# Ordering of the Pool engine's last mask-building instructions at the end of the projection block

A Trainium2 kernel in raw Bass, reviewed for correctness before it was run.

## The reference

~~~python
import numpy as np
import jax
import jax.numpy as jnp
def _softmax(x, axis=-1):
    return jax.nn.softmax(x, axis=axis)
def _gelu(x):
    return jax.nn.gelu(x, approximate=True)
def _silu(x):
    return jax.nn.silu(x)
def _sigmoid(x):
    return jax.nn.sigmoid(x)
def _layernorm(x, axis=-1, eps=1e-05):
    m = jnp.mean(x, axis=axis, keepdims=True)
    v = jnp.var(x, axis=axis, keepdims=True)
    return (x - m) / jnp.sqrt(v + eps)
def _scatter_add(tgt, idx, src, axis=0):
    return tgt.at[idx].add(src)
def _segment_sum(src, seg, n):
    return jax.ops.segment_sum(src, seg, n)
kernel_name = 'mk_prb_d1_jaxref_r4_77c99b'
def setup_inputs(seed: int=0):
    np.random.seed(seed)
    _w = jnp.asarray
    def _L0_attn_setup():
        import jax, jax.numpy as jnp
        import numpy as np
        B, N, D = (2, 512, 256)
        H, WS = (16, 128)
        DH = D // H
        HALF = WS // 2
        key = jax.random.key(seed)
        ks = jax.random.split(key, 5)
        return {'x': jax.random.normal(ks[0], (B, N, D), dtype=jnp.float32), 'Wqkv': jax.random.normal(ks[1], (D, 3 * D), dtype=jnp.float32) * 0.02, 'bqkv': jax.random.normal(ks[2], (3 * D,), dtype=jnp.float32) * 0.02, 'Wout': jax.random.normal(ks[3], (D, D), dtype=jnp.float32) * 0.02, 'bout': jax.random.normal(ks[4], (D,), dtype=jnp.float32) * 0.02}
    _L0_attn_in = _L0_attn_setup()
    def _L0_ffn_setup():
        import jax, jax.numpy as jnp
        import numpy as np
        NEG_INF = -1e+30
        def _moe_forward(x, router_w, router_b, w1, b1, w2, b2, top_k=2):
            B, S, D = x.shape
            E = router_w.shape[1]
            logits = jnp.einsum('bsd,de->bse', x, router_w) + router_b
            top_vals, top_idx = jax.lax.top_k(logits, top_k)
            keep = jax.nn.one_hot(top_idx, E, dtype=logits.dtype).sum(-2) > 0
            sparse_logits = jnp.where(keep, logits, NEG_INF)
            gating = jax.nn.softmax(sparse_logits, axis=-1)
            xf = x.reshape(-1, D)
            gf = gating.reshape(-1, E)
            h = jax.nn.relu(jnp.einsum('td,edh->eth', xf, w1) + b1[:, None, :])
            y = jnp.einsum('eth,ehd->etd', h, w2) + b2[:, None, :]
            out = jnp.einsum('etd,te->td', y, gf)
            return out.reshape(B, S, D)
        key = jax.random.key(seed)
        ks = jax.random.split(key, 5)
        B, S, D, E, H = (2, 512, 256, 8, 1024)
        scale = 0.02
        return {'x': jax.random.normal(ks[0], (B, S, D), dtype=jnp.float32), 'router_w': jax.random.normal(ks[1], (D, E), dtype=jnp.float32) * scale, 'router_b': jnp.zeros((E,), dtype=jnp.float32), 'w1': jax.random.normal(ks[2], (E, D, H), dtype=jnp.float32) * scale, 'b1': jnp.zeros((E, H), dtype=jnp.float32), 'w2': jax.random.normal(ks[3], (E, H, D), dtype=jnp.float32) * scale, 'b2': jnp.zeros((E, D), dtype=jnp.float32)}
    _L0_ffn_in = _L0_ffn_setup()
    _d = {'L0_attn_x': _L0_attn_in['x'], 'L0_attn_Wqkv': _L0_attn_in['Wqkv'], 'L0_attn_bqkv': _L0_attn_in['bqkv'], 'L0_attn_Wout': _L0_attn_in['Wout'], 'L0_attn_bout': _L0_attn_in['bout'], 'L0_ffn_router_w': _L0_ffn_in['router_w'], 'L0_ffn_router_b': _L0_ffn_in['router_b'], 'L0_ffn_w1': _L0_ffn_in['w1'], 'L0_ffn_b1': _L0_ffn_in['b1'], 'L0_ffn_w2': _L0_ffn_in['w2'], 'L0_ffn_b2': _L0_ffn_in['b2']}
    _x0 = _d['L0_attn_x']
    _d['L0_attn_x'] = jax.random.normal(jax.random.fold_in(jax.random.key(seed), 1), (8, 512, 256), dtype=_x0.dtype)
    del _x0
    return _d
def reference(L0_attn_x, L0_attn_Wqkv, L0_attn_bqkv, L0_attn_Wout, L0_attn_bout, L0_ffn_router_w, L0_ffn_router_b, L0_ffn_w1, L0_ffn_b1, L0_ffn_w2, L0_ffn_b2):
    def _L0_attn_ref(x, Wqkv, bqkv, Wout, bout):
        import jax, jax.numpy as jnp
        import numpy as np
        B, N, D = (2, 512, 256)
        H, WS = (16, 128)
        DH = D // H
        HALF = WS // 2
        b, n, d = x.shape
        scale = DH ** (-0.5)
        qkv = x @ Wqkv + bqkv
        q, k, v = jnp.split(qkv, 3, axis=-1)
        def heads(t):
            return t.reshape(b, n, H, DH).transpose(0, 2, 1, 3)
        q, k, v = (heads(q), heads(k), heads(v))
        scores = jnp.einsum('bhid,bhjd->bhij', q, k) * scale
        idx = jnp.arange(n)
        band = jnp.abs(idx[:, None] - idx[None, :]) <= HALF
        neg = jnp.asarray(jnp.finfo(scores.dtype).min, scores.dtype)
        scores = jnp.where(band[None, None], scores, neg)
        attn = jax.nn.softmax(scores, axis=-1)
        out = jnp.einsum('bhij,bhjd->bhid', attn, v)
        out = out.transpose(0, 2, 1, 3).reshape(b, n, d)
        return out @ Wout + bout
    def _L0_ffn_ref(x, router_w, router_b, w1, b1, w2, b2):
        import jax, jax.numpy as jnp
        import numpy as np
        NEG_INF = -1e+30
        def _moe_forward(x, router_w, router_b, w1, b1, w2, b2, top_k=2):
            B, S, D = x.shape
            E = router_w.shape[1]
            logits = jnp.einsum('bsd,de->bse', x, router_w) + router_b
            top_vals, top_idx = jax.lax.top_k(logits, top_k)
            keep = jax.nn.one_hot(top_idx, E, dtype=logits.dtype).sum(-2) > 0
            sparse_logits = jnp.where(keep, logits, NEG_INF)
            gating = jax.nn.softmax(sparse_logits, axis=-1)
            xf = x.reshape(-1, D)
            gf = gating.reshape(-1, E)
            h = jax.nn.relu(jnp.einsum('td,edh->eth', xf, w1) + b1[:, None, :])
            y = jnp.einsum('eth,ehd->etd', h, w2) + b2[:, None, :]
            out = jnp.einsum('etd,te->td', y, gf)
            return out.reshape(B, S, D)
        return _moe_forward(x, router_w, router_b, w1, b1, w2, b2, top_k=2)
    x = L0_attn_x
    xn = _layernorm(x, axis=-1)
    x = x + _L0_attn_ref(xn, L0_attn_Wqkv, L0_attn_bqkv, L0_attn_Wout, L0_attn_bout) + _L0_ffn_ref(xn, L0_ffn_router_w, L0_ffn_router_b, L0_ffn_w1, L0_ffn_b1, L0_ffn_w2, L0_ffn_b2)
    return x
_drawn_inputs = setup_inputs
def setup_inputs(seed=0):
    import zlib
    import numpy as np
    out = dict(_drawn_inputs(seed))
    spreads = {'L0_ffn_router_b': (0.0, 0.303), 'L0_ffn_b1': (0.0, 0.537), 'L0_ffn_b2': (0.0, 0.1)}
    factors = {'L0_attn_Wqkv': 6.085, 'L0_attn_bqkv': 7.665, 'L0_attn_Wout': 5.009, 'L0_attn_bout': 2.933}
    for name, (base, spread) in spreads.items():
        noise = np.random.default_rng([zlib.crc32(name.encode()), seed]).standard_normal(out[name].shape)
        drawn = base * np.exp(spread * noise) if base else spread * noise
        out[name] = jnp.asarray(drawn.astype(out[name].dtype))
    for name, factor in factors.items():
        out[name] = (out[name] * factor).astype(out[name].dtype)
    return out
~~~

## The kernel before

This version failed with a data race:

~~~text
RaceCondition: Serialization hazard (Pool instruction with Q7 core 4 reading SBUF partitions 64-79 then Pool instruction with Q7 core 0 reading SBUF partitions 64-79): the earlier instruction is Pool instruction #25 and engine Pool is only synchronized with Pool instructions through #24 when the current instruction issues; two Q7 cores both reading, or both writing, the same 16 SBUF partitions at the same time can corrupt data and hang the Pool engine (seen on trn2 hardware). Make the Pool engine wait for the earlier instruction's completion before it issues the current one.
Earlier instruction:
I-293 :  PL TensorScalarAffineSelect out=[dt.float32@band_set:[[256, 128], [1, 256]]] in=[R[Pool_val_2137108966_294], dt.float32@band_set:[[256, 128], [1, 256]]] base=128 pattern=[[-1, 256]] channel_multiplier=1 compare_op=AluOpType.is_ge fill_value=nan 
Current instruction:
I-296 :  PL TensorCopy out=[dt.float32@edge_set+8192:[[128, 64], [1, 128]]] in=[dt.float32@weights_qkv_set+2105600:[[32768, 64], [1, 128]]] 
~~~

Parts that the change does not touch are left out, as marked.

~~~python
import math
from contextlib import ExitStack
import concourse.bass as bass
from concourse import mybir
from concourse.alu_op_type import AluOpType as ALU
F32 = mybir.dt.float32
F32R = mybir.dt.float32r
I32 = mybir.dt.int32
U32 = mybir.dt.uint32
ACT = mybir.ActivationFunctionType
AX = mybir.AxisListType.X
P = 128
B, N, D = 8, 512, 256
T = B * N
H, DH = 16, 16
HALF = 64
E, F = 8, 1024
DC = D // P
FC = F // P
TB = N // P
NT = T // P
HC = P // DH
ROWS = 2 * P
STEPS = (2 * T + E * (ROWS - 1)) // ROWS
RING = 3
assert STEPS % RING == 0
SLOTS = STEPS * ROWS
HT = SLOTS // P
EPS = 1e-5
GP = 2
GROUPS = H // (2 * GP)
STACK = 12 * 16
WIDE = 3 * D + 2 * E
QW = N + HALF
QK_SPLIT = 4 * 2 * DC * N
SCALE = -DH ** -0.5
FAR = 3.0e38
ds = bass.ds
class Shared:
    def __init__(self, inputs):
        self.x, self.Wqkv, self.bqkv, self.bqk_cols = (inputs[n] for n in ("x", "Wqkv", "bqkv", "bqk_cols"))
        self.Wout, self.bout = inputs["Wout"], inputs["bout"]
        self.router_w, self.router_b = inputs["router_w"], inputs["router_b"]
        self.w1, self.b1_cols, self.w2, self.b2 = (inputs[n] for n in ("w1", "b1_cols", "w2", "b2"))
START = 1
def start(eng, sems):
    for sem in sems:
        eng.sem_inc(sem, START)
def load_stack(sp, g, b, n):
    q_st, k_st = g.q_heads, g.k_st
    src, c = (b, n * 2 * GP // HC) if n < GROUPS else (b + 1, 0)
    a, ring = n * GP % (HC // 2), n % 2
    for h in range(2):
        for at, q, k in ((0, g.hi_rows, g.hi_rows), (1, g.hi_rows, g.lo_rows), (2, g.lo_rows, g.hi_rows)):
            rows = slice(h * HALF + at * DH, h * HALF + (at + 1) * DH)
            sp.dma_start(q_st[rows, ring, :, h].bitcast(F32),
                         q[ds(src, 1), 0, c, h, :, a:a + GP].rearrange("b r a n -> (b r) a n")
                         ).then_inc(g.s_stack[ring], 16)
            sp.dma_start(k_st[rows, ring].bitcast(F32),
                         k[ds(src, 1), 1, c, h, :, a:a + GP].rearrange("b r a n -> (b r) a n")
                         ).then_inc(g.s_stack[ring], 16)
def norm_project(nc, g):
    with ExitStack() as ctx:
        def sb(name, shape, dt=F32):
            return ctx.enter_context(nc.sbuf_tensor(name, shape, dt))
        by = {"sp": [], "pool": [], "v": [], "act": [], "pe": []}
        def sem(name, engine):
            by[engine].append(ctx.enter_context(nc.semaphore(name)))
            return by[engine][-1]
        ps = ctx.enter_context(nc.psum_tensor("ps_project", [P, 8, 512], F32))
        w_raw = sb("w_raw", [P, DC, 3 * D])
        w_hi = sb("w_hi", [P, DC, WIDE], F32R)
        w_lo = sb("w_lo", [P, DC, 3 * D], F32R)
        rw_raw = sb("rw_raw", [P, DC, E])
        rb = sb("rb", [P, E])
        b_qk = sb("b_qk", [P, 2 * DC])
        b_s = sb("b_qk_scaled", [P, 2 * DC])
        x = g.pool[:, g.spare:g.spare + 2 * TB * D].rearrange("p (r t d) -> p r t d", r=2, t=TB)
        xn = g.pool[:, g.spare + 2 * TB * D:g.spare + 4 * TB * D].rearrange("p (r t d) -> p r t d", r=2, t=TB)
        stats = sb("stats", [P, TB, 6])
        mv = sb("mv", [P, TB, 2])
        var = sb("var", [P, TB])
        root = sb("root", [P, TB])
        rough = sb("rough", [P, TB])
        newton = sb("newton", [P, TB])
        rstd = sb("rstd", [P, TB])
        shift = sb("shift", [P, TB])
        xt_hi = sb("xt_hi", [P, 2, DC, N], F32R)
        xt_lo = sb("xt_lo", [P, 2, DC, N], F32R)
        lg = sb("lg", [P, TB, E])
        s_w = sem("s_w", "sp")
        s_whi = sem("s_whi", "act")
        s_wlo = sem("s_wlo", "v")
        s_ident = sem("s_ident", "pool")
        s_zero = sem("s_zero", "pool")
        s_const = sem("s_const", "pool")
        s_table = sem("s_table", "sp")
        s_x = sem("s_x", "sp")
        s_dve = sem("s_dve", "v")
        s_stats = sem("s_stats", "v")
        s_var = sem("s_var", "v")
        s_root = sem("s_root", "act")
        s_rstd = sem("s_rstd", "v")
        s_xn = sem("s_xn", "act")
        s_xnout = sem("s_xnout", "sp")
        s_tr = sem("s_tr", "pe")
        s_hi = sem("s_hi", "act")
        s_lo = sem("s_lo", "v")
        s_lglo = sem("s_lglo", "v")
        s_lgout = sem("s_lgout", "v")
        s_qk = sem("s_qk", "pe")
        s_qkhi = sem("s_qkhi", "act")
        s_bq = sem("s_bq", "act")
        s_qklo = sem("s_qklo", "v")
        s_qkstore = sem("s_qkstore", "sp")
        s_v = sem("s_v", "pe")
        s_vhi = sem("s_vhi", "act")
        s_vlo = sem("s_vlo", "v")
        bank_t, bank_qk, bank_v = (0, 1), (2, 3), 4
        qk_hi = g.pool[:, 0:2 * 2 * DC * N].rearrange("p (r m n) -> p r m n", r=2, m=2 * DC)
        qk_lo = g.pool[:, 2 * 2 * DC * N:4 * 2 * DC * N].rearrange("p (r m n) -> p r m n", r=2, m=2 * DC)
        x_rows = g.x.rearrange("b (t p) d -> b p t d", p=P)
        xn_rows = g.xn_dram.rearrange("(b t p) d -> b p t d", t=TB, p=P)
        QK0 = START + 1
        def more(b, ahead):
            return not isinstance(b, int) or b + ahead < B
        def each_batch(eng, batch):
            with eng.Fori(0, B // 2 - 1) as pair:
                for par in range(2):
                    batch(2 * pair + par, par)
            for par in range(2):
                batch(B - 2 + par, par)
        def v_tiles(n):
            return ps[:, bank_v + 2 * n:bank_v + 2 * n + 2, 0:D].rearrange("p t (c d) -> p t c d", c=DC)
        with nc.Block() as block:
            @block.sync
            def _(sp):
                start(sp, by["sp"])
                start(sp, g.s_stack)
                sp.sem_inc(s_qkstore, 64)
                def load(b, par):
                    sp.dma_start(x[:, par], x_rows[ds(b, 1)].rearrange("b p t d -> (b p) t d")
                                 ).then_inc(s_x, 16)
                load(0, 0)
                sp.dma_start(w_raw[:], g.Wqkv.rearrange("(c p) n -> p c n", p=P)).then_inc(s_w, 16)
                sp.dma_start(rw_raw[:], g.router_w.rearrange("(c p) e -> p c e", p=P)).then_inc(s_w, 16)
                sp.dma_start(rb[:], g.router_b.partition_broadcast(P)).then_inc(s_w, 16)
                sp.dma_start(b_qk[:], g.bqk_cols).then_inc(s_w, 16)
                sp.wait_ge(s_x, 16 + START)
                load(1, 1)
                def batch(b, par):
                    if more(b, 2):
                        sp.wait_ge(s_x, 16 * b + 32 + START)
                        sp.sem_inc(g.tick, 1)
                    sp.wait_ge(s_xn, b + 1 + START)
                    sp.sem_inc(g.tick, 1)
                    if more(b, 2):
                        load(b + 2, par)
                    sp.wait_ge(s_xnout, 16 * b + START)
                    sp.sem_inc(g.tick, 1)
                    sp.dma_start(xn_rows[ds(b, 1)].rearrange("b p t d -> (b p) t d"),
                                 xn[:, par]).then_inc(s_xnout, 16)
                    for half in range(2):
                        m = slice(half * DC, (half + 1) * DC)
                        sp.wait_ge(s_qklo, 4 * b + DC * half + DC + QK0)
                        sp.sem_inc(g.tick, 1)
                        for split, of in ((g.hi_dram, qk_hi), (g.lo_dram, qk_lo)):
                            sp.dma_start(split[ds(b, 1), m].rearrange("b m p n -> (b p) m n"),
                                         of[:, par, m]).then_inc(s_qkstore, 16)
                with sp.Fori(0, B // 2 - 2) as pair:
                    for par in range(2):
                        batch(2 * pair + par, par)
                sp.wait_ge(s_qkstore, 64 * (B - 4) + 64 + START)
                sp.wait_ge(s_zero, 3 + START)
                sp.dma_start(g.table_dram.rearrange("(p h) w -> p h w", p=P), g.plain.bitcast(F32)
                             ).then_inc(s_table, 16)
                batch(B - 4, 0)
                load_stack(sp, g, 0, 0)
                batch(B - 3, 1)
                load_stack(sp, g, 0, 1)
                batch(B - 2, 0)
                batch(B - 1, 1)
                sp.wait_ge(s_table, 16 + START)
                sp.wait_ge(s_xnout, 16 * B + START)
                sp.wait_ge(s_qkstore, 64 * B + 64 + START)
            @block.gpsimd
            def _(pool):
                start(pool, by["pool"])
                pool.memset(g.ident[:], 0.0).then_inc(s_ident, 1)
                pool.wait_ge(s_ident, 1 + START)
                pool.affine_select(out=g.ident[:], in_=g.ident[:], compare_op=ALU.not_equal, fill=1.0,
                                   base=0, pattern=[[-1, P]], channel_multiplier=1).then_inc(s_ident, 1)
                pool.memset(g.q_st[:].bitcast(F32), 0.0).then_inc(s_zero, 1)
                pool.memset(g.k_st[:].rearrange("p r a n -> p (r a n)").bitcast(F32), 0.0).then_inc(s_zero, 1)
                pool.memset(g.plain[:, :, 1], 0)
                pool.iota(g.plain[:, :, 0], [[0, HT]], base=T, channel_multiplier=0).then_inc(s_zero, 1)
                pool.memset(g.v_m[:].rearrange("p r h t d -> p (r h t d)").bitcast(F32), 0.0)
                pool.memset(g.band[:], 0.0)
                pool.memset(g.edge[:], 0.0)
                pool.memset(g.late, 0.0)
                pool.memset(g.ones, 1.0)
                pool.memset(g.before, 1.0).then_inc(s_const, 1)
                pool.wait_ge(s_const, 1 + START)
                pool.affine_select(out=g.band[:], in_=g.band[:], compare_op=ALU.is_ge, fill=FAR, base=0,
                                   pattern=[[1, 2 * P]], channel_multiplier=-1).then_inc(s_const, 1)
                pool.affine_select(out=g.edge[:], in_=g.edge[:], compare_op=ALU.is_ge, fill=FAR, base=0,
                                   pattern=[[1, P]], channel_multiplier=-1)
                pool.affine_select(out=g.late, in_=g.late, compare_op=ALU.is_ge, fill=FAR, base=0,
                                   pattern=[[-1, P]], channel_multiplier=1)
                pool.affine_select(out=g.before, in_=g.before, compare_op=ALU.is_gt, fill=0.0, base=0,
                                   pattern=[[1, P]], channel_multiplier=-1)
                pool.iota(g.expert_rank, [[-1, E]], base=E, channel_multiplier=0,
                          allow_small_or_imprecise_dtypes=True)
                pool.iota(g.step_iota, [[1, STEPS]], base=0, channel_multiplier=0,
                          allow_small_or_imprecise_dtypes=True)
                pool.iota(g.token, [[P, NT]], base=0, channel_multiplier=1,
                          allow_small_or_imprecise_dtypes=True).then_inc(s_const, 1)
                pool.wait_ge(s_const, 3 + START)
                pool.affine_select(out=g.band[:], in_=g.band[:], compare_op=ALU.is_ge, fill=FAR, base=2 * HALF,
                                   pattern=[[-1, 2 * P]], channel_multiplier=1)
                pool.tensor_copy(g.edge[HALF:P, :], g.late[HALF:P, :])
            @block.vector
            def _(v):
                start(v, by["v"])
                v.sem_inc(s_qklo, 1)
                def statistics(b, ring):
                    v.wait_ge(s_x, 16 * b + 16 + START)
                    for t in range(TB):
                        ins = v.bn_stats(stats[:, t, :], x[:, ring, t, :])
                    ins.then_inc(s_stats, 1)
                    v.wait_ge(s_stats, 2 * b + 1 + START)
                    v.sem_inc(g.tick, 1)
                    for t in range(TB):
                        ins = v.bn_aggr(mv[:, t, :], stats[:, t, :])
                    ins.then_inc(s_stats, 1)
                    v.wait_ge(s_stats, 2 * b + 2 + START)
                    v.tensor_scalar(var[:], mv[:, :, 1], EPS, None, ALU.add).then_inc(s_var, 1)
                def inverse_root(b, fresh=False):
                    if not fresh:
                        v.wait_ge(s_xn, b + START)
                        v.sem_inc(g.tick, 1)
                    v.wait_ge(s_root, b + 1 + START)
                    v.reciprocal(rough[:], root[:]).then_inc(s_dve, 1)
                    v.wait_ge(s_dve, 5 * b + 1 + START)
                    v.tensor_tensor(newton[:], rough[:], rough[:], ALU.mult).then_inc(s_dve, 1)
                    v.wait_ge(s_dve, 5 * b + 2 + START)
                    v.tensor_tensor(newton[:], newton[:], var[:], ALU.mult).then_inc(s_dve, 1)
                    v.wait_ge(s_dve, 5 * b + 3 + START)
                    v.tensor_scalar(newton[:], newton[:], -0.5, 1.5, ALU.mult, ALU.add).then_inc(s_dve, 1)
                    v.wait_ge(s_dve, 5 * b + 4 + START)
                    v.tensor_tensor(rstd[:], rough[:], newton[:], ALU.mult).then_inc(s_dve, 1)
                    v.wait_ge(s_dve, 5 * b + 5 + START)
                    v.scalar_tensor_tensor(out=shift[:], in0=mv[:, :, 0], scalar=-1.0, in1=rstd[:],
                                           op0=ALU.mult, op1=ALU.mult).then_inc(s_rstd, 1)
                def lo_of_tokens(b, ring):
                    for c in range(DC):
                        v.wait_ge(s_hi, 2 * b + c + 1 + START)
                        v.tensor_tensor(xt_lo[:, ring, c], ps[:, bank_t[c], :], xt_hi[:, ring, c].bitcast(F32),
                                        ALU.subtract).then_inc(s_lo, 1)
                statistics(0, 0)
                inverse_root(0, True)
                v.wait_ge(s_whi, 3 + START)
                v.wait_ge(s_bq, 2 + START)
                v.scalar_tensor_tensor(out=w_lo[:, :, 0:D], in0=w_raw[:, :, 0:D], scalar=SCALE,
                                       in1=w_hi[:, :, 0:D].bitcast(F32), op0=ALU.mult, op1=ALU.subtract
                                       ).then_inc(s_wlo, 1)
                v.tensor_tensor(w_lo[:, :, D:3 * D], w_raw[:, :, D:3 * D], w_hi[:, :, D:3 * D].bitcast(F32),
                                ALU.subtract).then_inc(s_wlo, 1)
                v.tensor_tensor(w_hi[:, :, 3 * D + E:WIDE], rw_raw[:], w_hi[:, :, 3 * D:3 * D + E].bitcast(F32),
                                ALU.subtract).then_inc(s_wlo, 1)
                lo_of_tokens(0, 0)
                statistics(1, 1)
                def batch(b, par):
                    for m in range(2 * DC):
                        if m == DC + 1 and more(b, 1):
                            lo_of_tokens(b + 1, 1 - par)
                        v.wait_ge(s_qkhi, 4 * b + m + 1 + START)
                        v.scalar_tensor_tensor(out=qk_lo[:, par, m].bitcast(F32R), in0=ps[:, bank_qk[m % 2], :],
                                               scalar=b_s[:, m:m + 1], in1=qk_hi[:, par, m],
                                               op0=ALU.add, op1=ALU.subtract).then_inc(s_qklo, 1)
                        if m == 0 and more(b, 1):
                            inverse_root(b + 1)
                        if m == 1 and more(b, 2):
                            statistics(b + 2, par)
                        if m >= DC:
                            n = m - DC
                            v.wait_ge(s_vhi, 2 * b + n + 1 + START)
                            v.tensor_tensor(g.v_of(b, 1, 2 * n).bitcast(F32R), v_tiles(n),
                                            g.v_of(b, 0, 2 * n), ALU.subtract).then_inc(s_vlo, 1)
                    lg_ps = ps[:, bank_v:bank_v + TB, D:D + 2 * E]
                    v.tensor_tensor(lg[:], lg_ps[:, :, E:2 * E],
                                    rb[:].unsqueeze(1).to_broadcast([P, TB, E]), ALU.add
                                    ).then_inc(s_lglo, 1)
                    v.wait_ge(s_lglo, b + 1 + START)
                    v.tensor_tensor(g.logits[:, ds(b * TB, TB), :], lg_ps[:, :, 0:E], lg[:], ALU.add
                                    ).then_inc(s_lgout, 1)
                each_batch(v, batch)
                v.wait_ge(s_lgout, B + START)
            @block.scalar
            def _(act):
                start(act, by["act"])
                def variance_root(b):
                    act.wait_ge(s_var, b + 1 + START)
                    act.activation(root[:], var[:], ACT.Sqrt).then_inc(s_root, 1)
                def hi_of_tokens(b, ring):
                    for c in range(DC):
                        act.wait_ge(s_tr, 2 * b + c + 1 + START)
                        act.activation(xt_hi[:, ring, c], ps[:, bank_t[c], :], ACT.Copy).then_inc(s_hi, 1)
                def norm(b, ring, fresh=False):
                    act.wait_ge(s_rstd, b + 1 + START)
                    if not fresh:
                        act.wait_ge(s_tr, 2 * b - 2 + START)
                        act.sem_inc(g.tick, 1)
                        act.wait_ge(s_xnout, 16 * b - 16 + START)
                    for t in range(TB):
                        ins = act.activation(xn[:, ring, t, :], x[:, ring, t, :], ACT.Identity,
                                             bias=shift[:, t:t + 1], scale=rstd[:, t:t + 1])
                    ins.then_inc(s_xn, 1)
                variance_root(0)
                norm(0, 0, True)
                act.wait_ge(s_w, 64 + START)
                act.activation(w_hi[:, :, 0:D], w_raw[:, :, 0:D], ACT.Copy, scale=SCALE).then_inc(s_whi, 1)
                act.activation(w_hi[:, :, D:3 * D], w_raw[:, :, D:3 * D], ACT.Copy).then_inc(s_whi, 1)
                act.activation(b_s[:, 0:DC], b_qk[:, 0:DC], ACT.Copy, scale=SCALE).then_inc(s_bq, 1)
                act.activation(b_s[:, DC:2 * DC], b_qk[:, DC:2 * DC], ACT.Copy).then_inc(s_bq, 1)
                act.activation(w_hi[:, :, 3 * D:3 * D + E], rw_raw[:], ACT.Copy).then_inc(s_whi, 1)
                hi_of_tokens(0, 0)
                act.wait_ge(s_bq, 2 + START)
                def batch(b, par):
                    for m in range(2 * DC):
                        if m == DC + 1 and more(b, 1):
                            hi_of_tokens(b + 1, 1 - par)
                        act.wait_ge(s_qk, 4 * b + m + 1 + START)
                        if m == 0:
                            act.wait_ge(s_qkstore, 64 * b + START)
                            act.sem_inc(g.tick, 1)
                        act.activation(qk_hi[:, par, m].bitcast(F32R), ps[:, bank_qk[m % 2], :], ACT.Identity,
                                       bias=b_s[:, m:m + 1]).then_inc(s_qkhi, 1)
                        if m == 0 and more(b, 1):
                            variance_root(b + 1)
                        if m == 1 and more(b, 1):
                            norm(b + 1, 1 - par)
                        if m >= DC:
                            n = m - DC
                            act.wait_ge(s_v, 2 * b + n + 1 + START)
                            act.activation(g.v_of(b, 0, 2 * n).bitcast(F32R), v_tiles(n), ACT.Copy).then_inc(s_vhi, 1)
                each_batch(act, batch)
            @block.tensor
            def _(pe):
                start(pe, by["pe"])
                pe.wait_ge(s_ident, 2 + START)
                def transpose_tokens(b, ring):
                    pe.wait_ge(s_xn, b + 1 + START)
                    for c in range(DC):
                        for t in range(TB):
                            ins = pe.transpose(ps[:, bank_t[c], t * P:(t + 1) * P],
                                               xn[:, ring, t, c * P:(c + 1) * P], g.ident[:])
                        ins.then_inc(s_tr, 1)
                transpose_tokens(0, 0)
                pe.wait_ge(s_wlo, 3 + START)
                def values(b, hi, lo, t):
                    n = 0
                    for c in range(DC):
                        for xx, w, end in ((hi, w_hi, WIDE), (hi, w_lo, 3 * D), (lo, w_hi, WIDE)):
                            ins = pe.matmul(ps[:, bank_v + t, 0:end - 2 * D], xx[:, c, t * P:(t + 1) * P],
                                            w[:, c, 2 * D:end], start=(n == 0), stop=(n == 5),
                                            skip_group_check=True)
                            n += 1
                    if t % 2:
                        ins.then_inc(s_v, 1)
                def batch(b, par):
                    hi, lo = xt_hi[:, par], xt_lo[:, par]
                    pe.wait_ge(s_lo, 2 * b + 2 + START)
                    pe.sem_inc(g.tick, 1)
                    for m in range(2 * DC):
                        pe.wait_ge(s_qklo, 4 * b + m - 1 + QK0)
                        n = 0
                        for c in range(DC):
                            for w, xx in ((w_hi, hi), (w_hi, lo), (w_lo, hi)):
                                ins = pe.matmul(ps[:, bank_qk[m % 2], :], w[:, c, m * P:(m + 1) * P],
                                                xx[:, c, :], start=(n == 0), stop=(n == 5))
                                n += 1
                        ins.then_inc(s_qk, 1)
                        if m == 1:
                            pe.wait_ge(s_vlo, 2 * b + START)
                            pe.sem_inc(g.tick, 1)
                            pe.wait_ge(s_lgout, b + START)
                        if m in (1, 2):
                            values(b, hi, lo, m - 1)
                        if m == 2 and more(b, 1):
                            transpose_tokens(b + 1, 1 - par)
                    values(b, hi, lo, 2)
                    values(b, hi, lo, 3)
                each_batch(pe, batch)
def attend(nc, g):
    with ExitStack() as ctx:
        def sb(name, shape, dt=F32):
            return ctx.enter_context(nc.sbuf_tensor(name, shape, dt))
        by = {"sp": [], "pool": [], "v": [], "act": [], "pe": []}
        def sem(name, engine):
            by[engine].append(ctx.enter_context(nc.semaphore(name)))
            return by[engine][-1]
        W = 2 * P
        SPAN = 3 * W + P
        ps = ctx.enter_context(nc.psum_tensor("ps_attend", [P, 8, 512], F32))
        wo_hi = sb("wo_hi", [P, DC, D], F32R)
        wo_lo = sb("wo_lo", [P, DC, D], F32R)
        b_o = sb("b_o", [P, D])
        b_v = sb("b_v", [P, DC])
        band, edge, v_m = g.band, g.edge, g.v_m
        top = sb("top", [P, 2, NT])
        win = sb("win", [P, NT])
        ratio = sb("ratio", [P, NT])
        denom = sb("denom", [P, NT])
        gate = sb("gate", [P, NT])
        total_i = sb("total_i", [P, E], I32)
        steps_i = sb("steps_i", [P, E], I32)
        steps = sb("steps", [P, E])
        steps_end = sb("steps_end", [P, E])
        first_row = sb("first_row", [P, E])
        slot = sb("slot", [P, 2, NT])
# ... lines 422 to 479 left out
        s_sent = ctx.enter_context(nc.semaphore("s_sent"))
# ... lines 481 to 491 left out
        with nc.Block() as block:
# ... lines 493 to 596 left out
            def _(v):
                start(v, by["v"])
                def mask(b, k, half, fresh=False):
# ... lines 600 to 605 left out
                    for i in (2 * half, 2 * half + 1):
                        cols = at_tile(i)
                        bank = bank_s[ring][i // 2]
                        ins = v.tensor_tensor_reduce(
                            out=wt[:, ring, cols], in0=ps[:, bank, cols.start % 512:(cols.stop - 1) % 512 + 1],
                            in1=edge[:] if i == TB - 1 else band[:], scale=1.0, scalar=FAR, op0=ALU.add, op1=ALU.min,
                            accum_out=low[:, ring, i:i + 1])
                        if i % 2:
# ... lines 614 to 771 left out
            def _(act):
# ... lines 773 to 792 left out
                def inverse_out(u, fresh):
                    act.wait_ge(s_invt, u + 1 + START)
                    if not fresh:
                        act.wait_ge(s_alo, u + START)
                    act.activation(inv_t[:, HALF:N], ps[:, bank_m, 0:N - HALF], ACT.Copy)
                    act.activation(inv_t[:, 0:HALF], ps[:, bank_m, N - HALF:N], ACT.Copy).then_inc(s_invs, 1)
                def hi_of_output(u, c, fresh):
                    act.wait_ge(s_a, u + 1 + START)
# ... lines 801 to 827 left out
            def _(pe):
                start(pe, by["pe"])
                def scores(b, k, fresh=False):
# ... lines 831 to 836 left out
                    at = (2 * GP * (group % 2) + 2 * a + h) * QW
                    q = q_st[:, at:at + QW + HALF]
                    kk = k_st[:, group % 2, a]
                    for i in range(TB - 1):
# ... lines 841 to 856 left out
                def weighted_values(b, k):
# ... lines 858 to 862 left out
                    hi, lo = pt[:, ring, 0], pt[:, ring, 1]
                    for t, (a, z, o) in enumerate(((3 * HALF, 3 * P, 0), (3 * P, 5 * P, HALF),
                                                   (5 * P, 7 * P, 3 * HALF), (0, 3 * HALF, 5 * HALF))):
                        for p, (vv, w) in enumerate(((0, hi), (0, lo), (1, hi))):
                            ins = pe.matmul(ps[:, bank_o, o:o + z - a], v_m[:, ring, vv, t, :], w[:, a:z],
# ... lines 868 to 922 left out
def experts(nc, g):
    with ExitStack() as ctx:
        def sb(name, shape, dt=F32):
            return ctx.enter_context(nc.sbuf_tensor(name, shape, dt))
        by = {"sp": [], "pool": [], "v": [], "act": [], "pe": []}
        def sem(name, engine):
            by[engine].append(ctx.enter_context(nc.semaphore(name)))
            return by[engine][-1]
        def dma_sem(name):
            return ctx.enter_context(nc.semaphore(name))
        ps = ctx.enter_context(nc.psum_tensor("ps_experts", [P, 8, 512], F32))
# ... lines 934 to 974 left out
        FG, MG = F // 2, FC // 2
# ... lines 976 to 1184 left out
def build(nc, g):
    with ExitStack() as ctx:
        def sb(name, shape, dt=F32):
            return ctx.enter_context(nc.sbuf_tensor(name, shape, dt))
        g.xn_dram = nc.dram_tensor("xn_rows", (T, D), F32).ap()
        g.hi_dram = nc.dram_tensor("qk_hi", (B, 2 * DC, P, N), F32).ap()
        g.lo_dram = nc.dram_tensor("qk_lo", (B, 2 * DC, P, N), F32).ap()
        g.table_dram = nc.dram_tensor("table", (SLOTS, 2), F32).ap()
# ... lines 1193 to 1211 left out
        g.logits = carve(NT, E)
        g.late, g.ones, g.before = carve(P), carve(P), carve(P)
        g.expert_rank, g.step_iota, g.token = carve(E), carve(STEPS), carve(NT)
        g.plain = carve(HT, 2, dt=I32)
# ... lines 1216 to 1236 left out
        g.tick = ctx.enter_context(nc.semaphore("tick"))
        g.s_stack = [ctx.enter_context(nc.semaphore(f"s_stack{ring}")) for ring in range(2)]
        g.hi_rows = g.hi_dram.rearrange("b (w c) (a h r) n -> b w c h r a n", w=2, h=2, r=DH)
        g.lo_rows = g.lo_dram.rearrange("b (w c) (a h r) n -> b w c h r a n", w=2, h=2, r=DH)
        with ExitStack() as front:
            g.q_st = front.enter_context(nc.sbuf_tensor("q_st", [P, 4 * GP * QW + HALF], F32R))
            g.q_heads = g.q_st[:, HALF:HALF + 4 * GP * QW].rearrange("p (r a h n) -> p r a h n", r=2, a=GP, h=2)[:, :, :, :, 0:N]
            g.band = front.enter_context(nc.sbuf_tensor("band", [P, 2 * P], F32))
            g.edge = front.enter_context(nc.sbuf_tensor("edge", [P, P], F32))
            g.v_m = front.enter_context(nc.sbuf_tensor("v_m", [P, 2, 2, TB, P], F32R))
            g.k_st = front.enter_context(nc.sbuf_tensor("k_st", [P, 2, GP, N], F32R))
# ... lines 1248 to 1256 left out
def kernel(**inputs):
# ... lines 1258 to 1261 left out
    g = Shared({
        name: nc.dram_tensor(f"in_{name}", a.shape, mybir.dt.from_np(a.dtype), kind="ExternalInput").ap()
        for name, a in arrays.items()})
    g.out = nc.dram_tensor("out", (B, N, D), F32, kind="ExternalOutput").ap()
# ... lines 1266 to 1269 left out
~~~

## The change

The Pool engine builds the attention masks and routing constants while the other engines run the projection. The change makes Pool wait for the second `affine_select` on `g.band` before it issues the half-height copy of `g.late` into `g.edge`, because that copy starts at partition 64 and spreads over the Q7 cores differently. It counts both steps on the existing `s_const` semaphore. Pool then waits for the copy itself, so nothing it runs in the next block can overlap the copy.

~~~diff
--- before.py
+++ after.py
@@ -216,10 +216,12 @@
                 pool.iota(g.token, [[P, NT]], base=0, channel_multiplier=1,
                           allow_small_or_imprecise_dtypes=True).then_inc(s_const, 1)
                 pool.wait_ge(s_const, 3 + START)
                 pool.affine_select(out=g.band[:], in_=g.band[:], compare_op=ALU.is_ge, fill=FAR, base=2 * HALF,
-                                   pattern=[[-1, 2 * P]], channel_multiplier=1)
-                pool.tensor_copy(g.edge[HALF:P, :], g.late[HALF:P, :])
+                                   pattern=[[-1, 2 * P]], channel_multiplier=1).then_inc(s_const, 1)
+                pool.wait_ge(s_const, 4 + START)
+                pool.tensor_copy(g.edge[HALF:P, :], g.late[HALF:P, :]).then_inc(s_const, 1)
+                pool.wait_ge(s_const, 5 + START)
             @block.vector
             def _(v):
                 start(v, by["v"])
                 v.sem_inc(s_qklo, 1)
~~~

## The check

The check is the build for the chip, then a run in the instruction-level simulator with its race detector on. The run must end, and the outputs must be finite and agree with the reference within bounds. The ways it can end:

A. it passes
B. a data race: two accesses to the same memory (SBUF, PSUM or DRAM) that nothing orders, a PSUM bank conflict among them
C. a semaphore race: a wait that different increments can meet, or an increment or clear that is not ordered with a wait and can change what the wait sees
D. deadlock or hang: instructions wait on each other for ever, whether the build finds the cycle, the simulator stops, or the run times out
E. NaN or inf turns up in an output or on the way
F. wrong values: finite, but they differ from the reference by more than the check allows
G. a read of memory that was never written or still holds another tile's data, or an access out of bounds
H. the build refuses the kernel: no space, an operand or instruction that the hardware rules do not allow, or a check of the builder such as low-precision accumulation
I. the chip stops the program with an error

## The review, before the run

**Reported hazard.** The tool message has core 4 reading partitions 64-79 for the `affine_select` on `g.band` (Pool #25). Core 0 then reads the same partitions for the copy. So the copy from `g.late[HALF:P, :]` hands partition 64 to core 0, while full-height instructions hand it to core 4. The Trainium skill's GPSIMD Engine Reference says consecutive Pool instructions are no barrier between Q7 cores and that a wait on the producer's semaphore is. The change adds that wait.

**Count on `s_const`.**
- `start(pool, by["pool"])` gives 1.
- The memset of `g.before` gives 2, which meets `wait_ge(s_const, 1 + START)`.
- The first select on `g.band` gives 3, and the iota of `g.token` gives 4, which meets `3 + START`.
- The second select on `g.band` gives 5, which meets `4 + START`.
- The copy gives 6, which meets `5 + START`.

No loop surrounds this code. At each new wait exactly one increment is outstanding and the full total is required, so no other increment can satisfy it. In the block shown, no other engine waits on `s_const`, so no threshold elsewhere shifts.

**Coverage of earlier Pool work.** The message says Pool was synchronized through #24, the token iota, when the copy issued. That already covered the selects on `g.edge` and `g.late`, which are the copy's destination and source. Waiting for #25 closes the remaining gap.

**Coverage after the copy.** The copy also writes `g.edge` partitions 64-127 with shifted cores. `pool.wait_ge(s_const, 5 + START)` orders any later Pool instruction after the copy. A trailing wait at block end is also used by `v.wait_ge(s_lgout, B + START)`.

**Other Pool instructions in the block.** Every memset, iota and select visible here covers partitions 0-127, so cores and partitions agree. The copy is the only one with an offset.

**Deadlock.** Both new waits depend only on Pool instructions issued before them. SP's wait `s_zero, 3 + START` and PE's wait `s_ident, 2 + START` are met by earlier Pool work.

**Mask values.** The change leaves them alone. `g.band` keeps `0 <= j - p <= 128`. `g.edge` keeps `j >= p` for p below 64 and `j <= p` above. That fits a last tile holding the last 64 and the first 64 queries, and it agrees with the rotation by `HALF` in `inverse_out`. All bytes of `g.late` are set by a memset before they are read.

**Rest of the projection block.** The old run stopped early, so these orders matter too.
- `s_qkstore` starts at 65 and gains 64 per batch. ACT's wait of `64 * b + START` means batch b-2 is stored before its ring half is rewritten.
- PE's wait `4 * b + m - 1 + QK0` allows for the extra `v.sem_inc(s_qklo, 1)` and holds each q/k bank until its previous low part has been read.
- `xn` reuse waits on `s_tr` and `s_xnout`. `x` is reloaded only after `s_xn`.
- PE waits on `s_vlo` and `s_lgout` before it rewrites banks 4-7.
- `load_stack` follows a wait for the stores of batches 0-3 and for the zeroing of `q_st` and `k_st`.

**Least trust.** The Pool streams of `attend` and `experts` are not shown. The old run stopped at Pool instruction 26, so it says nothing about them. Another Pool instruction starting above partition 0 could raise the same hazard there if Pool has not waited for the earlier ones, and an ordinary cross-engine race could also be waiting. The copy cannot be party to either on the Pool side, since it has completed.

Chances: A 0.71, B 0.13, C 0.03, D 0.03, E 0.02, F 0.05, G 0.01, H 0.01, I 0.01.

Forecast: A.

## The result

The version failed with a semaphore race.

~~~text
SemaphoreRace: Activation (I-877) waits for semaphore $127 s_qkstore >= 449, which can be met by SP (I-211) (incremented it to 401), SP (I-212) (incremented it to 417), SP (I-215) (incremented it to 433), SP (I-216) (incremented it to 449) and also by SP (I-236) (incremented it to 465), SP (I-237) (incremented it to 481), SP (I-240) (incremented it to 497), SP (I-241) (incremented it to 513): on hardware the wait may pass after either.
~~~

## The repair

A later version passed the same check. Against the failing version:

~~~diff
--- before.py
+++ after.py
@@ -106,19 +106,19 @@
         s_tr = sem("s_tr", "pe")
         s_hi = sem("s_hi", "act")
         s_lo = sem("s_lo", "v")
         s_lglo = sem("s_lglo", "v")
         s_lgout = sem("s_lgout", "v")
         s_qk = sem("s_qk", "pe")
         s_qkhi = sem("s_qkhi", "act")
         s_bq = sem("s_bq", "act")
         s_qklo = sem("s_qklo", "v")
-        s_qkstore = sem("s_qkstore", "sp")
+        s_qkstore = [sem("s_qkstore0", "sp"), sem("s_qkstore1", "sp")]
         s_v = sem("s_v", "pe")
         s_vhi = sem("s_vhi", "act")
         s_vlo = sem("s_vlo", "v")
         bank_t, bank_qk, bank_v = (0, 1), (2, 3), 4
         qk_hi = g.pool[:, 0:2 * 2 * DC * N].rearrange("p (r m n) -> p r m n", r=2, m=2 * DC)
         qk_lo = g.pool[:, 2 * 2 * DC * N:4 * 2 * DC * N].rearrange("p (r m n) -> p r m n", r=2, m=2 * DC)
         x_rows = g.x.rearrange("b (t p) d -> b p t d", p=P)
         xn_rows = g.xn_dram.rearrange("(b t p) d -> b p t d", t=TB, p=P)
         QK0 = START + 1
@@ -131,19 +131,18 @@
             for par in range(2):
                 batch(B - 2 + par, par)
         def v_tiles(n):
             return ps[:, bank_v + 2 * n:bank_v + 2 * n + 2, 0:D].rearrange("p t (c d) -> p t c d", c=DC)
         with nc.Block() as block:
             @block.sync
             def _(sp):
                 start(sp, by["sp"])
                 start(sp, g.s_stack)
-                sp.sem_inc(s_qkstore, 64)
                 def load(b, par):
                     sp.dma_start(x[:, par], x_rows[ds(b, 1)].rearrange("b p t d -> (b p) t d")
                                  ).then_inc(s_x, 16)
                 load(0, 0)
                 sp.dma_start(w_raw[:], g.Wqkv.rearrange("(c p) n -> p c n", p=P)).then_inc(s_w, 16)
                 sp.dma_start(rw_raw[:], g.router_w.rearrange("(c p) e -> p c e", p=P)).then_inc(s_w, 16)
                 sp.dma_start(rb[:], g.router_b.partition_broadcast(P)).then_inc(s_w, 16)
                 sp.dma_start(b_qk[:], g.bqk_cols).then_inc(s_w, 16)
                 sp.wait_ge(s_x, 16 + START)
@@ -160,35 +159,37 @@
                     sp.sem_inc(g.tick, 1)
                     sp.dma_start(xn_rows[ds(b, 1)].rearrange("b p t d -> (b p) t d"),
                                  xn[:, par]).then_inc(s_xnout, 16)
                     for half in range(2):
                         m = slice(half * DC, (half + 1) * DC)
                         sp.wait_ge(s_qklo, 4 * b + DC * half + DC + QK0)
                         sp.sem_inc(g.tick, 1)
                         for split, of in ((g.hi_dram, qk_hi), (g.lo_dram, qk_lo)):
                             sp.dma_start(split[ds(b, 1), m].rearrange("b m p n -> (b p) m n"),
-                                         of[:, par, m]).then_inc(s_qkstore, 16)
+                                         of[:, par, m]).then_inc(s_qkstore[par], 16)
                 with sp.Fori(0, B // 2 - 2) as pair:
                     for par in range(2):
                         batch(2 * pair + par, par)
-                sp.wait_ge(s_qkstore, 64 * (B - 4) + 64 + START)
+                for par in range(2):
+                    sp.wait_ge(s_qkstore[par], 32 * (B - 4) + START)
                 sp.wait_ge(s_zero, 3 + START)
                 sp.dma_start(g.table_dram.rearrange("(p h) w -> p h w", p=P), g.plain.bitcast(F32)
                              ).then_inc(s_table, 16)
                 batch(B - 4, 0)
                 load_stack(sp, g, 0, 0)
                 batch(B - 3, 1)
                 load_stack(sp, g, 0, 1)
                 batch(B - 2, 0)
                 batch(B - 1, 1)
                 sp.wait_ge(s_table, 16 + START)
                 sp.wait_ge(s_xnout, 16 * B + START)
-                sp.wait_ge(s_qkstore, 64 * B + 64 + START)
+                for par in range(2):
+                    sp.wait_ge(s_qkstore[par], 32 * B + START)
             @block.gpsimd
             def _(pool):
                 start(pool, by["pool"])
                 pool.memset(g.ident[:], 0.0).then_inc(s_ident, 1)
                 pool.wait_ge(s_ident, 1 + START)
                 pool.affine_select(out=g.ident[:], in_=g.ident[:], compare_op=ALU.not_equal, fill=1.0,
                                    base=0, pattern=[[-1, P]], channel_multiplier=1).then_inc(s_ident, 1)
                 pool.memset(g.q_st[:].bitcast(F32), 0.0).then_inc(s_zero, 1)
                 pool.memset(g.k_st[:].rearrange("p r a n -> p (r a n)").bitcast(F32), 0.0).then_inc(s_zero, 1)
@@ -328,19 +329,19 @@
                 act.activation(w_hi[:, :, 3 * D:3 * D + E], rw_raw[:], ACT.Copy).then_inc(s_whi, 1)
                 hi_of_tokens(0, 0)
                 act.wait_ge(s_bq, 2 + START)
                 def batch(b, par):
                     for m in range(2 * DC):
                         if m == DC + 1 and more(b, 1):
                             hi_of_tokens(b + 1, 1 - par)
                         act.wait_ge(s_qk, 4 * b + m + 1 + START)
                         if m == 0:
-                            act.wait_ge(s_qkstore, 64 * b + START)
+                            act.wait_ge(s_qkstore[par], 32 * (b - par) + START)
                             act.sem_inc(g.tick, 1)
                         act.activation(qk_hi[:, par, m].bitcast(F32R), ps[:, bank_qk[m % 2], :], ACT.Identity,
                                        bias=b_s[:, m:m + 1]).then_inc(s_qkhi, 1)
                         if m == 0 and more(b, 1):
                             variance_root(b + 1)
                         if m == 1 and more(b, 1):
                             norm(b + 1, 1 - par)
                         if m >= DC:
                             n = m - DC
~~~

## Which parts matter

Each of these was run through the same check:

- only the part of the repair at lines 140 to 140 (from `sp.sem_inc(s_qkstore, 64)`) of the failing version: deadlocked ("DeadlockException: Deadlock detected! / simulate(): machine quiescent with 9 timeline(s) still parked — deadlock: /   core 0 I-1002: parked on SemWait { wait: SyncWait { sync_type: semaphore, id: 120, ant_name: Some("s_lo"), wait_mode: sem_ge_reg, wait_value: None, wait_reg: Some("PE_tmp_999") }, receive_overhead_ns: 12 }")

## Why

**The fault.** All four stores of every batch count on one semaphore: `of[:, par, m]).then_inc(s_qkstore, 16)`. `start` leaves it at 1 and `sp.sem_inc(s_qkstore, 64)` brings it to 65. Each batch adds 4 × 16 = 64, so the full total through batch b is 65 + 64(b + 1). Before overwriting ring half `par`, the scalar engine waits with `act.wait_ge(s_qkstore, 64 * b + START)`. That is the full total through batch b-2.

The message's 449 equals 64 × 7 + 1, so it is the wait of batch 7, which writes ring half 1 and needs batch 5's stores. Through batch 4 the total is 385. Batch 5's four stores take it to 401, 417, 433 and 449. Batch 6's take it to 465, 481, 497 and 513. These are the two groups the tool lists.

**Why both groups can be in flight.** SP issues batch 6's first two stores after `s_qklo` reaches 4 × 6 + 2 + 2 = 28, which concerns the data in the other ring half. No SP wait on `s_qkstore` stands between batch 5's stores and batch 6's. The gate `sp.wait_ge(s_xnout, 16 * b + START)` covers the `xn` store, not these.

The scalar engine reaches its wait only after PE has passed `s_qklo` ≥ 29, so batch 6's first stores may already have been issued. Part of batch 6's increments can then stand in for part of batch 5's. A count of 449 does not say which stores finished.

If the wait passes early, `act.activation(qk_hi[:, par, m]...` overwrites a half that a batch 5 store may still be reading. The vector engine's writes to `qk_lo` follow from it.

**The repair.** It gives each ring half its own semaphore: `then_inc(s_qkstore[par], 16)` with `act.wait_ge(s_qkstore[par], 32 * (b - par) + START)`. For batch 7 the threshold is 32 × 6 + 1 = 193, which is batches 1, 3 and 5 at 64 each plus 1.

Batch 7's own stores come only after the scalar engine has passed this wait. So 193 is everything issued on that semaphore, and nothing else can supply it. This cures the ordering rather than silencing the check. The SP waits become 32 × 4 + 1 = 129 and 32 × 8 + 1 = 257 per half. Batches 0 and 1 wait for 1, so the head start of 64 is no longer needed.

**The part that was run.** Removing only `sp.sem_inc(s_qkstore, 64)` lowers every total by 64.
- SP's wait `64 * (B - 4) + 64 + START` asks for 321, but batches 0 to 3 give only 257.
- In SP's code that wait stands before `batch(B - 4, 0)`, whose stores would add the missing 64. SP therefore waits on its own later code.
- SP's batch 4 also holds `load(b + 2, par)` for batch 6. By code order the vector engine's `statistics(b + 2, par)` in batch 4 waits for that load, and it stands before `lo_of_tokens(b + 1, 1 - par)`.
- PE at batch 5 then waits for `s_lo` ≥ 13, which fits the parked `s_lo` wait in the message.

So that line is bookkeeping for the two-batch lead. Removing it belongs to the repair only together with the new thresholds.

**Unrelated lines.** The Pool waits on `s_const` play no part. The repair leaves them alone and the repaired version passes. The shared semaphore was already in the earlier version, whose run reported the Pool hazard instead.

**Not settled.** The thresholds of batches 2, 3, 4 and 6 follow the same arithmetic, but whether those waits are exposed too is not shown. Batch 5's wait for 321 is covered, because SP waits for 321 itself before it issues batch 4's stores. The evidence does not say why the tool named batch 7's. A smaller cure would keep one semaphore and make SP wait for batch b-1's stores before issuing batch b's. It is not run.

## On a chip

It could do harm on a chip. The Trainium skill's page "DMA: Bandwidth & Descriptors" says that a DMA runs on up to 16 DMA engines, each of which adds its increment separately as its own data lands, and that two transfers sharing a semaphore can let a wait pass before the older one has landed, with stale data seen on trn2. By the code, a straggling batch 5 store could then send batch 7's values to batch 5's rows in DRAM; no chip run of this kernel is shown.

## The review in hindsight

The review gave C a chance of 0.03. The step that went wrong is: "`s_qkstore` starts at 65 and gains 64 per batch. ACT's wait of `64 * b + START` means batch b-2 is stored before its ring half is rewritten." The totals are right. The conclusion assumes that batch b-2's increments all arrive before any of batch b-1's, and this was not checked.

The review did apply the right test to `s_const`: "exactly one increment is outstanding and the full total is required". Put to `s_qkstore`, the test fails. At the wait for 64b + 1, batch b-1's stores may have been issued too, so the wait asks for less than the outstanding total.

The neighbouring code showed the contrast. SP waits `s_x, 16 * b + 32 + START` before it issues `load(b + 2, par)`, and `s_xnout, 16 * b + START` before the next `xn` store. Apart from SP's one wait before `batch(B - 4, 0)`, no such wait precedes the stores on `s_qkstore`.

The Pool part was right. Its counts on `s_const` hold, and the repaired version passes with those lines unchanged. The least trust was placed in the Pool streams of later phases, while the fault lay in a line the review had closed as safe.

## What to carry to other kernels

For every wait on a DMA semaphore, list all transfers on it that may have been issued by then. If the threshold is below their full total, the issuer did not wait for the earlier transfers before it issued the later ones, and nothing else has shown the waiting engine that the earlier ones landed, a later transfer's increments can stand in for an earlier one's. In a double-buffered store, give each ring half its own semaphore and check that its next store cannot be issued until the wait has passed. When a head start on a semaphore is removed, recompute every threshold on it, because the removal alone deadlocked here.
